# A change to a kernel

A Trainium2 kernel in raw Bass. Each change is traced through the code before it is run; then its result is given, and at the end why.

## The inputs

From the reference program:

~~~python
kernel_name = 'mk_flamingo_gated_d1_seqx_r2_5f55a1'
~~~

The reference program's inputs, by name, type and shape:

~~~text
x: float32 [8, 512, 512]
ctx_1024: float32 [8, 512, 512]
g_xattn: float32 [1]
g_ffn: float32 [1]
L0_xattn_wqg: float32 [512]
L0_xattn_bqg: float32 [512]
L0_xattn_wkg: float32 [512]
L0_xattn_bkg: float32 [512]
L0_xattn_wvg: float32 [512]
L0_xattn_bvg: float32 [512]
L0_xattn_wql: float32 [512]
L0_xattn_bql: float32 [512]
L0_xattn_wkl: float32 [512]
L0_xattn_bkl: float32 [512]
L0_xattn_wvl: float32 [512]
L0_xattn_bvl: float32 [512]
L0_xattn_wp: float32 [512]
L0_xattn_bp: float32 [512]
L0_ffn_w1: float32 [2048, 512]
L0_ffn_b1: float32 [2048]
L0_ffn_w2: float32 [512, 2048]
L0_ffn_b2: float32 [512]
~~~

## The kernel

This version passes the check below.

~~~python
from contextlib import ExitStack
import concourse.bass as bass
from concourse import mybir
P = 128
F32 = mybir.dt.float32
BF16 = mybir.dt.bfloat16
ALU = mybir.AluOpType
ACT = mybir.ActivationFunctionType
AX = mybir.AxisListType
RMAX = bass.bass_isa.ReduceOp.max
EPS = 1e-5
QP = 127.0
MIN_RANGE = 1e-6
MAGIC = 12582912.0
def gated_xattn_ffn(nc, x, ctx, ctxT, gates, cols, bp, b2, wk, bk_blocks, wk_blocks, bq_rows, w1T, w2T, out):
    B, N, D = x.shape
    HID = w1T.shape[1]
    NH = D // P
    NT = N // P
    KH = HID // P
    T = B * NT
    SCALE = float(D) ** -0.5
    PIECES = 8
    PW = NH * HID // PIECES
    SLOTS = 3
    CH = 4
    CW = KH // CH * N
    SPILLED = B - SLOTS
    HEAD = P + 1
    assert (B, N, D, HID) == (8, 512, 512, 2048)
    x_v = x.rearrange("b (p i) d -> b p i d", i=NT)
    ctx_v = ctx.rearrange("b (p i) d -> b p i d", i=NT)
    out_v = out.rearrange("b (p i) d -> b p i d", i=NT)
    w1_v = w1T.rearrange("(k p) (a n) -> p k a n", p=P, a=PIECES // NH)
    w2_v = w2T.rearrange("(q k p) n -> q p k n", p=P, q=PIECES)
    spill = nc.dram_tensor("spilled_hidden", (SPILLED * CH, P, CW), F32, kind="Internal").ap()
    with ExitStack() as es:
        def sb(name, shape, dt):
            return es.enter_context(nc.sbuf_tensor(name, shape, dt))
        def sem(name):
            return es.enter_context(nc.semaphore(name))
        X = sb("X", [P, B, NT, D], F32)
        w1q = sb("w1q", [P, NH * HID], BF16)
        w2q = sb("w2q", [P, KH * D], BF16)
        ring = sb("ring", [P, SLOTS * CH, CW], F32)
        mid = sb("mid", [P, 3072], F32)
        ident = sb("ident", [P, P], F32)
        identb = sb("identb", [P, P], BF16)
        colv = sb("colv", [P, 9 * NH + KH], F32)
        tg = sb("tg", [P, 2], F32)
        st = sb("st", [P, NT, 6], F32)
        ln = sb("ln", [P, 5, NT], F32)
        ve1 = sb("ve1", [P, NT], F32)
        nmean1 = sb("nmean1", [P, NT], F32)
        rstd1 = sb("rstd1", [P, NT], F32)
        nmr1 = sb("nmr1", [P, NT], F32)
        half = sb("half", [P, T], F32)
        acol = sb("acol", [P, 2 * NH], F32)
        nbq = sb("nbq", [P, 2 * NH], F32)
        wp2 = sb("wp2", [P, 2 * NH], F32)
        pfence = sb("pfence", [P, 1], F32)
        fence = sb("fence", [P, 1], F32)
        mx = sb("mx", [P, 2 * NH], F32)
        nb = sb("nb", [P, 2 * NH], F32)
        Z = sb("Z", [P, 2 * NH], F32)
        rZ = sb("rZ", [P, 2 * NH], F32)
        rw = sb("rw", [P, 2 * NH], F32)
        sums = sb("sums", [P, T], F32)
        nmean = sb("nmean", [P, T], F32)
        ssq = sb("ssq", [P, T], F32)
        mxd = sb("mxd", [P, T], F32)
        rstd = sb("rstd", [P, T], F32)
        hmax = sb("hmax", [P, B * CH], F32)
        bias1 = sb("bias1", [P, KH], F32)
        sc = sb("sc", [P, 24], F32)
        (W1MAX, W1ALL, SW1, ISW1, W2MAX, W2ALL, SW2, ISW2, XMAX, XALL, XROOT, SX, ISX, S1,
         HMAX, HALL, SH, ISH, S2, PHALF) = (sc[:, i:i + 1] for i in range(20))
        w1max4, w2max4 = hmax[:, 0:4], hmax[:, 4:8]
        flat = ring[:, :, :].rearrange("p c n -> p (c n)")
        place = [0]
        def cut(n):
            place[0] += n
            assert place[0] <= 2 * CH * CW
            return flat[:, place[0] - n:place[0]]
        k_sb = [cut(NT * NH * HEAD).rearrange("p (i h e) -> p i h e", i=NT, h=NH) for _ in range(2)]
        cT_sb = [cut(NT * D).rearrange("p (h i n) -> p h i n", h=NH, i=NT) for _ in range(2)]
        q_sb = cut(NT * D).rearrange("p (i h d) -> p i h d", i=NT, h=NH)
        sq_sb = cut(NT * D).rearrange("p (i d) -> p i d", i=NT)
        S_sb = cut(2 * D).rearrange("p (j e) -> p j e", e=P)
        E_sb = cut(2 * D).rearrange("p (j e) -> p j e", e=P)
        dg_sb = cut(2 * D).rearrange("p (j e) -> p j e", e=P)
        M_sb = cut(D).rearrange("p (h e) -> p h e", h=NH)
        L_sb = cut(P)
        ones = cut(P)
        sel = cut(40)
        w_stage = flat[:, 2 * CH * CW:]
        w2f = w2q[:, :].bitcast(F32)
        Tn_sb = w2f[:, 0:1024].rearrange("p (j e) -> p j e", e=P)
        W2o = w2f[:, 1024:2048].rearrange("p (j e) -> p j e", e=P)
        bvb = w2f[:, 2048:3072].rearrange("p (j e) -> p j e", e=P)
        c_sb = w2f[:, 3072:3584]
        Tl_sb = w2f[:, 3584:4096].rearrange("p (h e) -> p h e", h=NH)
        wk_rows = w2f[:, 0:1024].rearrange("p (j e) -> p j e", e=P)
        Rh = mid[:, 0:1024]
        wkm = mid[:, 1024:2048]
        ksum = mid[:, 2048:2560].rearrange("p (h e) -> p h e", h=NH)
        bpt = mid[:, 2560:3072]
        xqT = mid[:, :].bitcast(BF16).rearrange("p (s k n) -> p s k n", s=SLOTS, k=NH)
        b2t = mid[:, 0:512]
        hq = w1q[:, :].rearrange("p (c k n) -> p c k n", c=CH, n=N)
        WQ, BQ, WV, BV = \
            [[colv[:, (4 * g + c) * NH:(4 * g + c + 1) * NH] for g in range(2)] for c in range(4)]
        WP = colv[:, 8 * NH:9 * NH]
        B1 = colv[:, 9 * NH:9 * NH + KH]
        PS = es.enter_context(nc.psum_tensor("PS", [P, 8, 512], F32))
        psG = PS[:, 0:2, 0:2 * HEAD].rearrange("p a (h e) -> p a h e", h=2)
        psR = PS[:, 0:2, :].rearrange("p a (h e) -> p (a h) e", e=P)
        psT = PS[:, 2:4, :].rearrange("p a (h e) -> p (a h) e", e=P)
        psK = PS[0:40, 4, :]
        psA = PS[0:8, 4, 0:P]
        psC = PS[:, 4, :]
        O_BANK = [5, 6, 7, 5]
        psX = PS[:, 4:6, :].bitcast(BF16).rearrange("p a (k n) -> p (a k) n", n=N)
        cols_in, gates_in, wk_in, bp_in, blocks_in, b2_in = (sem(n) for n in
            ("cols_in", "gates_in", "wk_in", "bp_in", "blocks_in", "b2_in"))
        x_in = [sem(f"x_in{s}") for s in range(2)]
        k_in = [sem(f"k_in{s}") for s in range(2)]
        cT_in = [sem(f"cT_in{s}") for s in range(2)]
        w1_in = sem("w1_in")
        w2_in = sem("w2_in")
        zeroed = sem("zeroed")
        ident_ready = sem("ident_ready")
        consts = sem("consts")
        tanh_ready = sem("tanh_ready")
        setup = sem("setup")
        bn_done, ln_step, ln1_done, pow_done, nmr_done = (sem(n) for n in
            ("bn_done", "ln_step", "ln1_done", "pow_done", "nmr_done"))
        q_done, ks_step, g_done, sk_done, rh_done = (sem(n) for n in
            ("q_done", "ks_step", "g_done", "sk_done", "rh_done"))
        a_step, aT_done, L_done, r_done = (sem(n) for n in ("a_step", "aT_done", "L_done", "r_done"))
        gw_done, s_done, nb_done, exp_done = (sem(n) for n in ("gw_done", "s_done", "nb_done", "exp_done"))
        rz_done, rw_done, dg_done, t_done, tn_done, tl_done = (sem(n) for n in
            ("rz_done", "rw_done", "dg_done", "t_done", "tn_done", "tl_done"))
        m_done, c_done, csb_done, xc_done = (sem(n) for n in ("m_done", "c_done", "csb_done", "xc_done"))
        o_done, x2_done, nm_done, sq_done, mxd_done = (sem(n) for n in
            ("o_done", "x2_done", "nm_done", "sq_done", "mxd_done"))
        fence_done, ve_done, rstd_done = (sem(n) for n in ("fence_done", "ve_done", "rstd_done"))
        w1_step, w1y_done, w1q_done = (sem(n) for n in ("w1_step", "w1y_done", "w1q_done"))
        w1_all, w2_all, x_all, h_all = (sem(n) for n in ("w1_all", "w2_all", "x_all", "h_all"))
        w2_step, w2y_done, w2q_done = (sem(n) for n in ("w2_step", "w2y_done", "w2q_done"))
        xs_step, xs_pow, scales = (sem(n) for n in ("xs_step", "xs_pow", "scales"))
        y_done, xq_done, xT_done, xqT_done = (sem(n) for n in ("y_done", "xq_done", "xT_done", "xqT_done"))
        h_done, gelu_done, hm_done = (sem(n) for n in ("h_done", "gelu_done", "hm_done"))
        spilled = [sem(f"spilled{s}") for s in range(SLOTS)]
        back_in = [[sem(f"back_in{s}_{c}") for c in range(CH)] for s in range(SLOTS)]
        hs_step, hscale = sem("hs_step"), sem("hscale")
        b2_done, xb_done, hy_done, hq_done = (sem(n) for n in ("b2_done", "xb_done", "hy_done", "hq_done"))
        hq_used = [sem(f"hq_used{c}") for c in range(CH)]
        out_done, stored = sem("out_done"), sem("stored")
        def loads(b, s):
            return (b - s) * 8 + 16
        def on(b):
            return not isinstance(b, int) or 0 <= b < B
        def wait(eng, semaphore, n):
            if not isinstance(n, int) or n > 0:
                eng.wait_ge(semaphore, n)
        def steps(eng, body):
            for b in range(-2, 2):
                body(b, b % 2)
            with eng.Fori(0, (B - 4) // 2) as j:
                for s in range(2):
                    body(2 * j + 2 + s, s)
            for b in range(B - 2, B + 2):
                body(b, b % 2)
        def groups(eng, body):
            with eng.Fori(0, B // SLOTS) as j:
                for s in range(SLOTS):
                    body(SLOTS * j + s, s, j, False)
            for g in range(B // SLOTS * SLOTS, B):
                body(g, g % SLOTS, g // SLOTS, g == B - 1)
        def positions(eng, body):
            with eng.Fori(0, 2) as j:
                for k in range(SLOTS):
                    body(SLOTS * j + k, j * -SPILLED + (SPILLED + k), (SPILLED + k) % SLOTS, j,
                         j if k % 2 == 0 else j * -1 + 1)
            for p in range(2 * SLOTS, B):
                body(p, (p + SPILLED) % B, (p + SPILLED) % SLOTS, p // SLOTS, p % 2)
        block = es.enter_context(nc.Block())
        @block.sync
        def _(sp):
            def load_x(b, s):
                wait(sp, bn_done, 4 * (b - 1))
                sp.dma_start(X[:, b, :, :], x_v[b]).then_inc(x_in[s], 16)
            def load_k(b, s):
                wait(sp, ks_step, 3 * (b - 1))
                wait(sp, g_done, b - 1)
                sp.dma_start(k_sb[s][:, :, :, 0:P],
                             ctx_v[b].rearrange("p i (h e) -> p i h e", h=NH)).then_inc(k_in[s], 16)
            def load_cT(b, s):
                wait(sp, o_done, 4 * (b - 1))
                sp.dma_start(cT_sb[s], ctxT[b]).then_inc(cT_in[s], 16)
            def load_w2(q):
                sp.wait_ge(w1q_done, q + 1)
                sp.dma_start(w_stage[:, bass.ds(q * PW, PW)].rearrange("p (k n) -> p k n", n=D),
                             w2_v[q]).then_inc(w2_in, 16)
            load_x(0, 0)
            load_k(0, 0)
            load_x(1, 1)
            load_k(1, 1)
            load_cT(0, 0)
            for k in range(NH):
                sp.dma_start(w_stage.rearrange("p (k a n) -> p k a n", k=NH, n=PW)[:, k], w1_v[:, k]).then_inc(w1_in, 16)
            load_cT(1, 1)
            load_x(2, 0)
            load_k(2, 0)
            load_x(3, 1)
            def refill(b, s):
                load_cT(b, s)
                if on(b + 1):
                    load_k(b + 1, 1 - s)
                if on(b + 2):
                    load_x(b + 2, s)
                load_w2(b - 2)
            with sp.Fori(0, (B - 4) // 2) as j:
                for s in range(2):
                    refill(2 * j + 2 + s, s)
            for b in range(B - 2, B):
                refill(b, b % 2)
            for q in range(B - 2, B):
                load_w2(q)
            for g in range(SPILLED):
                for c in range(CH):
                    sp.wait_ge(gelu_done, KH * g + (c + 1) * KH // CH)
                    sp.dma_start(spill[g * CH + c], ring[:, (g % SLOTS) * CH + c, :]).then_inc(spilled[g % SLOTS], 16)
            for p in range(B):
                if p + SLOTS < B:
                    g, s = (p + SLOTS + SPILLED) % B, (p + SPILLED) % SLOTS
                    for c in range(CH):
                        sp.wait_ge(hq_done, CH * p + c + 1)
                        if p == 0 and c == 0:
                            for n in range(SLOTS):
                                sp.wait_ge(spilled[n], 16 * CH * len(range(n, SPILLED, SLOTS)))
                        sp.dma_start(ring[:, s * CH + c, :], spill[g * CH + c]).then_inc(back_in[s][c], 16)
                if p >= 1:
                    g = (p - 1 + SPILLED) % B
                    sp.wait_ge(out_done, NT * (p + 1))
                    sp.dma_start(out_v[g], X[:, g, :, :]).then_inc(stored, 16)
            g = (B - 1 + SPILLED) % B
            for i in range(NT):
                sp.wait_ge(out_done, NT * B + i + 1)
                sp.dma_start(out_v[g, :, i, :], X[:, g, i, :]).then_inc(stored, 16)
            sp.wait_ge(stored, 16 * (B - 1 + NT))
        @block.gpsimd
        def _(pool):
            nc.gpsimd.memset(ident[:, :], 0.0).then_inc(zeroed, 1)
            nc.gpsimd.memset(L_sb[0:40, :], 0.0).then_inc(zeroed, 1)
            nc.gpsimd.memset(Rh[0:40, :], 0.0).then_inc(zeroed, 1)
            nc.gpsimd.memset(sel[:, 0:32], 0.0)
            nc.gpsimd.memset(sel[:, 32:40], 1.0)
            nc.gpsimd.memset(ones, 1.0)
            nc.gpsimd.memset(half[:, :], -0.5)
            nc.gpsimd.memset(PHALF, 0.5)
            for s in range(2):
                nc.gpsimd.memset(k_sb[s][:, :, :, P:HEAD], 1.0).then_inc(consts, 1)
            pool.wait_ge(zeroed, 3)
            nc.gpsimd.affine_select(out=ident[:, :], in_=ident[:, :], compare_op=ALU.not_equal, fill=1.0, base=0,
                                    pattern=[[-1, P]], channel_multiplier=1).then_inc(ident_ready, 1)
            def diagonals(b):
                wait(pool, t_done, b)
                pool.wait_ge(rw_done, b + 1)
                nc.gpsimd.tensor_tensor(pfence[:, :], half[:, 0:1], half[:, 0:1], ALU.add).then_inc(fence_done, 1)
                for j in range(2 * NH):
                    nc.gpsimd.tensor_scalar(dg_sb[:, j, :], ident[:, :], rw[:, j:j + 1], 1.0,
                                            ALU.mult, ALU.mult).then_inc(dg_done, 1)
            def add_row(b):
                pool.wait_ge(csb_done, b + 1)
                nc.gpsimd.tensor_tensor(X[:, b, :, :], X[:, b, :, :],
                                        c_sb.rearrange("p (i d) -> p i d", i=1).to_broadcast([P, NT, D]),
                                        ALU.add).then_inc(xc_done, 1)
            def rstd_x(b):
                pool.wait_ge(ln1_done, 2 * b + 2)
                wait(pool, q_done, 4 * b)
                wait(pool, fence_done, b - 1)
                nc.gpsimd.tensor_tensor(rstd1[:, :], ve1[:, :], half[:, 0:NT], ALU.pow).then_inc(pow_done, 1)
                pool.wait_ge(pow_done, b + 1)
                nc.gpsimd.tensor_tensor(nmr1[:, :], nmean1[:, :], rstd1[:, :], ALU.mult).then_inc(nmr_done, 1)
            def key_sum(b, s):
                pool.wait_ge(k_in[s], loads(b, s))
                wait(pool, sk_done, b)
                k = k_sb[s]
                nc.gpsimd.tensor_tensor(ksum, k[:, 0, :, 0:P], k[:, 1, :, 0:P], ALU.add).then_inc(ks_step, 1)
                for i in range(2, NT):
                    pool.wait_ge(ks_step, 3 * b + i - 1)
                    nc.gpsimd.tensor_tensor(ksum, ksum, k[:, i, :, 0:P], ALU.add).then_inc(ks_step, 1)
            def rstd_out(b):
                pool.wait_ge(ve_done, b + 1)
                nc.gpsimd.tensor_tensor(rstd[:, bass.ds(4 * b, 4)], ssq[:, bass.ds(4 * b, 4)], half[:, 0:4],
                                        ALU.pow).then_inc(rstd_done, 1)
            def step(b, s):
                if on(b):
                    diagonals(b)
                if on(b - 1):
                    add_row(b - 1)
                if on(b + 2):
                    rstd_x(b + 2)
                    key_sum(b + 2, s)
                if isinstance(b, int) and b == -1:
                    pool.wait_ge(ident_ready, 1)
                    pool.wait_ge(w1_step, 5)
                    nc.gpsimd.partition_all_reduce(W1ALL, W1MAX, P, RMAX).then_inc(w1_all, 1)
                if on(b - 2):
                    rstd_out(b - 2)
            steps(pool, step)
            pool.wait_ge(xs_step, 3)
            nc.gpsimd.partition_all_reduce(XALL, XMAX, P, RMAX).then_inc(x_all, 1)
            pool.wait_ge(x_all, 1)
            nc.gpsimd.tensor_tensor(XROOT, XALL, PHALF, ALU.pow).then_inc(xs_pow, 1)
            pool.wait_ge(w2_step, 5)
            nc.gpsimd.partition_all_reduce(W2ALL, W2MAX, P, RMAX).then_inc(w2_all, 1)
            pool.wait_ge(w2_step, 7)
            pool.wait_ge(mxd_done, B)
            for n, q in enumerate((3, 2, 0, 1)):
                w = w_stage[:, q * CW:(q + 1) * CW]
                nc.gpsimd.tensor_scalar(w, w, ISW2, MAGIC, ALU.mult, ALU.add).then_inc(w2y_done, 1)
                pool.wait_ge(w2y_done, n + 1)
                nc.gpsimd.tensor_scalar(w2q[:, q * CW:(q + 1) * CW], w, -MAGIC, 1.0,
                                        ALU.add, ALU.mult).then_inc(w2q_done, 1)
            pool.wait_ge(hs_step, 1)
            nc.gpsimd.partition_all_reduce(HALL, HMAX, P, RMAX).then_inc(h_all, 1)
            pool.wait_ge(b2_done, 1)
            def position(p, g, s, turn, par):
                xg = X[:, g, :, :]
                nc.gpsimd.tensor_tensor(xg, xg, b2t.rearrange("p (i d) -> p i d", i=1).to_broadcast([P, NT, D]),
                                        ALU.add).then_inc(xb_done, 1)
            positions(pool, position)
        @block.scalar
        def _(act):
            act.dma_start(colv[:, :], cols).then_inc(cols_in, 16)
            act.dma_start(tg[:, :], gates.to_broadcast([P, 2])).then_inc(gates_in, 16)
            act.dma_start(wk_rows.rearrange("p j e -> p (j e)"), wk.to_broadcast([P, 2 * D])).then_inc(wk_in, 16)
            act.dma_start(bpt, bp.to_broadcast([P, D])).then_inc(bp_in, 16)
            act.wait_ge(zeroed, 3)
            act.dma_start(Rh[0:8, :], bk_blocks).then_inc(blocks_in, 16)
            act.dma_start(wkm[32:40, :], wk_blocks).then_inc(blocks_in, 16)
            act.dma_start(L_sb[32:40, :], bq_rows).then_inc(blocks_in, 16)
            act.wait_ge(gates_in, 16)
            nc.scalar.activation(tg[:, :], tg[:, :], ACT.Tanh).then_inc(tanh_ready, 1)
            def squares(b):
                wait(act, mxd_done, b)
                act.wait_ge(nm_done, b + 1)
                for i in range(NT):
                    nc.scalar.activation(sq_sb[:, i, :], X[:, b, i, :], ACT.Square,
                                         bias=nmean[:, bass.ds(4 * b + i, 1)],
                                         accum_out=ssq[:, bass.ds(4 * b + i, 1)]).then_inc(sq_done, 1)
            def quantise_w1(q):
                w = w_stage[:, bass.ds(q * PW, PW)]
                nc.scalar.activation(w, w, ACT.Copy, scale=ISW1, bias=MAGIC).then_inc(w1y_done, 1)
                act.wait_ge(w1y_done, q + 1)
                nc.scalar.activation(w1q[:, bass.ds(q * PW, PW)], w, ACT.Copy, bias=-MAGIC).then_inc(w1q_done, 1)
            def weights_out(b):
                wait(act, c_done, b)
                wait(act, m_done, 4 * b)
                act.wait_ge(t_done, b + 1)
                nc.scalar.activation(Tn_sb[:, 0:NH, :], psT[:, 0:NH, :], ACT.Copy).then_inc(tn_done, 1)
            def local_out(b):
                for h in range(NH):
                    nc.scalar.activation(Tl_sb[:, h, :], psT[:, NH + h, :], ACT.Copy,
                                         scale=WV[1][:, h:h + 1]).then_inc(tl_done, 1)
                nc.scalar.activation(Tn_sb[:, NH:, :], psT[:, NH:, :], ACT.Copy).then_inc(tn_done, 1)
            def left_rows(b):
                act.wait_ge(aT_done, b + 1)
                wait(act, r_done, b)
                nc.scalar.activation(L_sb[0:8, :], psA, ACT.Copy).then_inc(L_done, 1)
            def normalise(b):
                act.wait_ge(nmr_done, b + 1)
                wait(act, g_done, b)
                for i in range(NT):
                    nc.scalar.activation(q_sb[:, i].rearrange("p h d -> p (h d)"), X[:, b, i, :], ACT.Identity,
                                         scale=rstd1[:, i:i + 1], bias=nmr1[:, i:i + 1]).then_inc(q_done, 1)
            def exponentials(b):
                wait(act, t_done, b)
                wait(act, rz_done, b)
                act.wait_ge(nb_done, b + 1)
                for j in range(2 * NH):
                    nc.scalar.activation(E_sb[:, j, :], S_sb[:, j, :], ACT.Exp, scale=SCALE, bias=nb[:, j:j + 1],
                                         accum_out=Z[:, j:j + 1]).then_inc(exp_done, 1)
            def step(b, s):
                if on(b - 2):
                    squares(b - 2)
                if on(b):
                    if isinstance(b, int) and b == 0:
                        act.wait_ge(w1_step, 7)
                    quantise_w1(b)
                    weights_out(b)
                if on(b + 1):
                    left_rows(b + 1)
                if on(b):
                    local_out(b)
                if on(b + 2):
                    normalise(b + 2)
                if on(b + 1):
                    exponentials(b + 1)
            steps(act, step)
            act.wait_ge(t_done, B)
            act.wait_ge(scales, 1)
            def group(g, s, turn, last):
                act.wait_ge(spilled[s], 16 * CH * turn)
                for h in range(KH):
                    c = h // (KH // CH)
                    if h == 0 and s == 0:
                        act.wait_ge(hm_done, CH * SLOTS * turn)
                    if h == 0 and s > 0:
                        act.wait_ge(hm_done, (turn * SLOTS) * CH)
                    if s == 2 and h == 0:
                        act.wait_ge(w2q_done, 4)
                    act.wait_ge(h_done, KH * g + h + 1)
                    nc.scalar.activation(ring[:, s * CH + c, (h % CH) * N:(h % CH + 1) * N], PS[:, h % 4, :], ACT.Gelu,
                                         scale=S1, bias=bias1[:, h:h + 1]).then_inc(gelu_done, 1)
            groups(act, group)
            act.wait_ge(h_done, KH * B)
            act.dma_start(b2t, b2.to_broadcast([P, D])).then_inc(b2_in, 16)
            act.wait_ge(hscale, 1)
            def position(p, g, s, turn, par):
                for c in range(CH):
                    act.wait_ge(back_in[s][c], 16 * turn)
                    r = ring[:, s * CH + c, :]
                    nc.scalar.activation(r, r, ACT.Copy, scale=ISH, bias=MAGIC).then_inc(hy_done, 1)
            positions(act, position)
        @block.vector
        def _(dve):
            V = nc.vector
            dve.sem_inc(out_done, NT)
            dve.wait_ge(cols_in, 16)
            dve.wait_ge(consts, 2)
            dve.wait_ge(wk_in, 16)
            for g in range(2):
                for h in range(NH):
                    j = NH * g + h
                    V.tensor_scalar(W2o[:, j, :], wk_rows[:, j, :], WQ[g][:, h:h + 1], None, ALU.mult)
                    V.tensor_scalar(bvb[:, j, :], ones, BV[g][:, h:h + 1], None, ALU.mult)
                V.tensor_scalar(nbq[:, NH * g:NH * g + NH], BQ[g], float(N), None, ALU.mult)
            dve.wait_ge(tanh_ready, 1)
            for g in range(2):
                V.tensor_scalar(wp2[:, NH * g:NH * g + NH], WP, 2.0, tg[:, 0:1], ALU.mult, ALU.mult)
            dve.wait_ge(bp_in, 16)
            V.tensor_scalar(bpt, bpt, tg[:, 0:1], None, ALU.mult)
            dve.wait_ge(ident_ready, 1)
            V.tensor_copy(identb[:, :], ident[:, :]).then_inc(setup, 1)
            def statistics(b, s):
                dve.wait_ge(x_in[s], loads(b, s))
                for i in range(NT):
                    V.bn_stats(st[:, i, :], X[:, b, i, :]).then_inc(bn_done, 1)
                wait(dve, nmr_done, b)
                dve.wait_ge(bn_done, 4 * b + 4)
                V.tensor_tensor(ln[:, 0], st[:, :, 1], st[:, :, 4], ALU.add).then_inc(ln_step, 1)
                V.tensor_tensor(ln[:, 1], st[:, :, 1], st[:, :, 4], ALU.subtract).then_inc(ln_step, 1)
                V.tensor_tensor(ln[:, 2], st[:, :, 2], st[:, :, 5], ALU.add).then_inc(ln_step, 1)
                dve.wait_ge(ln_step, 5 * b + 3)
                V.tensor_tensor(ln[:, 3], ln[:, 1], ln[:, 1], ALU.mult).then_inc(ln_step, 1)
                V.tensor_scalar(ln[:, 4], ln[:, 2], 1.0 / D, EPS, ALU.mult, ALU.add).then_inc(ln_step, 1)
                V.tensor_scalar(nmean1[:, :], ln[:, 0], -0.5, None, ALU.mult).then_inc(ln1_done, 1)
                dve.wait_ge(ln_step, 5 * b + 5)
                V.scalar_tensor_tensor(ve1[:, :], ln[:, 3], 0.25, ln[:, 4], ALU.mult, ALU.add).then_inc(ln1_done, 1)
            def key_rows(b):
                dve.wait_ge(sk_done, b + 1)
                wait(dve, r_done, b)
                V.tensor_tensor(Rh[32:40, :].rearrange("p (a n) -> p a n", a=2),
                                PS[32:40, 4:5, :].to_broadcast([8, 2, D]),
                                wkm[32:40, :].rearrange("p (a n) -> p a n", a=2), ALU.mult).then_inc(rh_done, 1)
            def columns(b):
                dve.wait_ge(g_done, b + 1)
                wait(dve, aT_done, b)
                for g in range(2):
                    V.tensor_tensor(acol[:, NH * g:NH * g + NH].rearrange("p (a h) -> p a h", a=2), psG[:, :, :, P],
                                    WQ[g].rearrange("p (a h) -> p a h", a=2), ALU.mult).then_inc(a_step, 1)
                dve.wait_ge(a_step, 3 * b + 2)
                V.tensor_tensor(acol[:, :], acol[:, :], nbq[:, :], ALU.add).then_inc(a_step, 1)
            def products(b):
                wait(dve, exp_done, 8 * b)
                for g in range(2):
                    V.tensor_tensor(S_sb[:, NH * g:NH * g + NH, :].rearrange("p (a h) e -> p a h e", a=2),
                                    psG[:, :, :, 0:P],
                                    W2o[:, NH * g:NH * g + NH, :].rearrange("p (a h) e -> p a h e", a=2),
                                    ALU.mult).then_inc(gw_done, 1)
            def scores(b):
                dve.wait_ge(r_done, b + 1)
                dve.wait_ge(gw_done, 3 * b + 2)
                V.tensor_copy(fence[:, :], nbq[:, 0:1]).then_inc(gw_done, 1)
                for j in range(2 * NH):
                    V.tensor_tensor_reduce(S_sb[:, j, :], S_sb[:, j, :], psR[:, j, :], 1.0, -3.0e38, ALU.add, ALU.max,
                                           mx[:, j:j + 1]).then_inc(s_done, 1)
                dve.wait_ge(s_done, 8 * b + 8)
                V.tensor_scalar(nb[:, :], mx[:, :], -SCALE, None, ALU.mult).then_inc(nb_done, 1)
            def largest_square(b):
                dve.wait_ge(sq_done, 4 * b + 4)
                V.tensor_reduce(mxd[:, bass.ds(4 * b, 4)], sq_sb, AX.X, ALU.max).then_inc(mxd_done, 1)
                V.tensor_scalar(ssq[:, bass.ds(4 * b, 4)], ssq[:, bass.ds(4 * b, 4)], 1.0 / D, EPS,
                                ALU.mult, ALU.add).then_inc(ve_done, 1)
            def w1_max():
                dve.wait_ge(w1_in, 16 * NH)
                for k in range(NH):
                    V.tensor_reduce(w1max4[:, k:k + 1], w_stage[:, k * HID:(k + 1) * HID], AX.X, ALU.max,
                                    apply_absolute_value=True).then_inc(w1_step, 1)
                dve.wait_ge(w1_step, 4)
                V.tensor_reduce(W1MAX, w1max4, AX.X, ALU.max).then_inc(w1_step, 1)
            def w1_scale():
                dve.wait_ge(w1_all, 1)
                V.tensor_scalar(SW1, W1ALL, MIN_RANGE, 1.0 / QP, ALU.max, ALU.mult).then_inc(w1_step, 1)
                dve.wait_ge(w1_step, 6)
                V.reciprocal(ISW1, SW1).then_inc(w1_step, 1)
            def weights(b):
                dve.wait_ge(exp_done, 8 * b + 8)
                V.reciprocal(rZ[:, :], Z[:, :]).then_inc(rz_done, 1)
                wait(dve, dg_done, 8 * b)
                dve.wait_ge(rz_done, b + 1)
                V.tensor_tensor(rw[:, :], rZ[:, :], wp2[:, :], ALU.mult).then_inc(rw_done, 1)
            def add_product(b, tiles):
                for i in tiles:
                    dve.wait_ge(xc_done, b + 1)
                    dve.wait_ge(o_done, 4 * b + i + 1)
                    V.scalar_tensor_tensor(X[:, b, i, :], PS[:, O_BANK[i], :], 1.0, X[:, b, i, :], ALU.mult, ALU.add,
                                           accum_out=sums[:, bass.ds(4 * b + i, 1)]).then_inc(x2_done, 1)
            def means(b):
                dve.wait_ge(x2_done, 4 * b + 4)
                V.tensor_scalar(nmean[:, bass.ds(4 * b, 4)], sums[:, bass.ds(4 * b, 4)],
                                -1.0 / D, None, ALU.mult).then_inc(nm_done, 1)
            def constant_row(b):
                wait(dve, xc_done, b)
                dve.wait_ge(c_done, b + 1)
                V.tensor_tensor(c_sb, psC, bpt, ALU.add).then_inc(csb_done, 1)
            def value_weights(b):
                wait(dve, o_done, 4 * b)
                dve.wait_ge(tn_done, 2 * b + 2)
                for h in range(NH):
                    V.scalar_tensor_tensor(M_sb[:, h, :], Tn_sb[:, h, :], WV[0][:, h:h + 1], Tl_sb[:, h, :],
                                           ALU.mult, ALU.add).then_inc(m_done, 1)
            def step(b, s):
                if on(b):
                    weights(b)
                if on(b + 2):
                    statistics(b + 2, s)
                if on(b + 1):
                    columns(b + 1)
                    key_rows(b + 1)
                    products(b + 1)
                if on(b - 2):
                    largest_square(b - 2)
                if on(b + 1):
                    scores(b + 1)
                if on(b - 1):
                    add_product(b - 1, range(NT - 1))
                if on(b):
                    constant_row(b)
                if on(b - 1):
                    add_product(b - 1, range(NT - 1, NT))
                    means(b - 1)
                if on(b):
                    value_weights(b)
                if isinstance(b, int) and b == -1:
                    w1_max()
                    w1_scale()
            steps(dve, step)
            dve.wait_ge(ve_done, B)
            V.reciprocal(sums[:, :], ssq[:, :]).then_inc(xs_step, 1)
            dve.wait_ge(mxd_done, B)
            dve.wait_ge(xs_step, 1)
            V.tensor_tensor(mxd[:, :], mxd[:, :], sums[:, :], ALU.mult).then_inc(xs_step, 1)
            dve.wait_ge(xs_step, 2)
            V.tensor_reduce(XMAX, mxd[:, :], AX.X, ALU.max).then_inc(xs_step, 1)
            def w2_max(k):
                dve.wait_ge(w2_in, 16 * PIECES)
                V.tensor_reduce(w2max4[:, k:k + 1], w_stage[:, k * CW:(k + 1) * CW], AX.X, ALU.max,
                                apply_absolute_value=True).then_inc(w2_step, 1)
            w2_max(0)
            w2_max(1)
            dve.wait_ge(xs_pow, 1)
            dve.wait_ge(rstd_done, B)
            V.tensor_scalar(SX, XROOT, MIN_RANGE, 1.0 / QP, ALU.max, ALU.mult).then_inc(xs_step, 1)
            dve.wait_ge(xs_step, 4)
            V.reciprocal(ISX, SX).then_inc(xs_step, 1)
            V.tensor_tensor(S1, SX, SW1, ALU.mult).then_inc(xs_step, 1)
            dve.wait_ge(xs_step, 6)
            V.tensor_scalar(rstd[:, :], rstd[:, :], ISX, None, ALU.mult).then_inc(xs_step, 1)
            V.tensor_scalar(bias1[:, :], B1, S1, None, ALU.mult).then_inc(scales, 1)
            def quantise_x(g, s, turn):
                if not (isinstance(g, int) and g == 0):
                    dve.wait_ge(spilled[s], 16 * CH * turn)
                if s == 2:
                    dve.wait_ge(w2q_done, 2)
                dve.wait_ge(xs_step, 7)
                yt = ring[:, s * CH + 3, :].rearrange("p (i d) -> p i d", i=NT)
                xq = ring[:, s * CH + 2, 0:CW // 2].bitcast(BF16)
                for i in range(NT):
                    V.tensor_scalar(yt[:, i, :], X[:, g, i, :],
                                    nmean[:, bass.ds(4 * g + i, 1)], rstd[:, bass.ds(4 * g + i, 1)],
                                    ALU.add, ALU.mult).then_inc(y_done, 1)
                dve.wait_ge(y_done, 4 * g + 4)
                V.tensor_scalar(xq, yt.rearrange("p i d -> p (i d)"), MAGIC, MAGIC, ALU.add,
                                ALU.subtract).then_inc(xq_done, 1)
            def evacuate(g, s):
                dve.wait_ge(xT_done, g + 1)
                V.tensor_copy(xqT[:, s], psX).then_inc(xqT_done, 1)
            def group_max(g, s, c):
                dve.wait_ge(gelu_done, KH * g + (c + 1) * KH // CH)
                V.tensor_reduce(hmax[:, bass.ds(CH * g + c, 1)], ring[:, s * CH + c, :], AX.X, ALU.max,
                                apply_absolute_value=True).then_inc(hm_done, 1)
            quantise_x(0, 0, 0)
            evacuate(0, 0)
            w2_max(2)
            w2_max(3)
            dve.wait_ge(w2_step, 4)
            V.tensor_reduce(W2MAX, w2max4, AX.X, ALU.max).then_inc(w2_step, 1)
            dve.wait_ge(w2_all, 1)
            V.tensor_scalar(SW2, W2ALL, MIN_RANGE, 1.0 / QP, ALU.max, ALU.mult).then_inc(w2_step, 1)
            dve.wait_ge(w2_step, 6)
            V.reciprocal(ISW2, SW2).then_inc(w2_step, 1)
            def group(g, s, turn, last):
                if not last:
                    quantise_x(g + 1, (s + 1) % SLOTS, turn + (s + 1) // SLOTS)
                group_max(g, s, 0)
                group_max(g, s, 1)
                if not last:
                    evacuate(g + 1, (s + 1) % SLOTS)
                group_max(g, s, 2)
                group_max(g, s, 3)
            groups(dve, group)
            dve.wait_ge(hm_done, B * CH)
            V.tensor_reduce(HMAX, hmax[:, :], AX.X, ALU.max).then_inc(hs_step, 1)
            dve.wait_ge(h_all, 1)
            V.tensor_scalar(SH, HALL, MIN_RANGE, 1.0 / QP, ALU.max, ALU.mult).then_inc(hs_step, 1)
            dve.wait_ge(hs_step, 2)
            V.reciprocal(ISH, SH).then_inc(hscale, 1)
            V.scalar_tensor_tensor(S2, SH, SW2, tg[:, 1:2], ALU.mult, ALU.mult).then_inc(hs_step, 1)
            dve.wait_ge(hs_step, 3)
            dve.wait_ge(b2_in, 16)
            V.tensor_scalar(b2t, b2t, S2, None, ALU.mult).then_inc(b2_done, 1)
            def finish(p, g, par):
                dve.wait_ge(xb_done, p + 1)
                dve.wait_ge(hq_used[CH - 1], p + 1)
                for i in range(NT):
                    xi = X[:, g, i, :]
                    V.scalar_tensor_tensor(xi, PS[:, par * NT + i, :], S2, xi,
                                           ALU.mult, ALU.add).then_inc(out_done, 1)
            def chunk(p, s, c):
                dve.wait_ge(hy_done, CH * p + c + 1)
                dve.wait_ge(hq_used[c], p)
                V.tensor_scalar(hq[:, c].rearrange("p k n -> p (k n)"), ring[:, s * CH + c, :], MAGIC, None,
                                ALU.subtract).then_inc(hq_done, 1)
            for c in range(CH - 1):
                chunk(0, SPILLED % SLOTS, c)
            def position(p, g, s, turn, par):
                chunk(p, s, CH - 1)
                if not (isinstance(p, int) and p == B - 1):
                    for c in range(CH - 1):
                        chunk(p + 1, (s + 1) % SLOTS, c)
                finish(p, g, par)
            positions(dve, position)
        @block.tensor
        def _(pe):
            pe.wait_ge(setup, 1)
            pe.wait_ge(blocks_in, 48)
            def gram(b, s):
                pe.wait_ge(k_in[s], loads(b, s))
                wait(pe, s_done, 8 * b)
                pe.wait_ge(q_done, 4 * b + 4)
                for h in range(NH):
                    for i in range(NT):
                        mm = nc.tensor.matmul(psG[:, h // 2, h % 2, :], q_sb[:, i, h, :], k_sb[s][:, i, h, :],
                                              start=(i == 0), stop=(i == NT - 1))
                mm.then_inc(g_done, 1)
            def key_sums(b):
                wait(pe, csb_done, b - 1)
                pe.wait_ge(ks_step, 3 * b + 3)
                nc.tensor.matmul(psK, sel, ksum.rearrange("p h e -> p (h e)"), start=True, stop=True).then_inc(sk_done, 1)
            def normalised(b):
                pe.wait_ge(dg_done, 8 * b + 8)
                wait(pe, tn_done, 2 * b)
                for j in range(2 * NH):
                    mm = nc.tensor.matmul(psT[:, j, :], E_sb[:, j, :], dg_sb[:, j, :], start=True, stop=True)
                mm.then_inc(t_done, 1)
            def turn_columns(b):
                pe.wait_ge(rh_done, b + 1)
                pe.wait_ge(a_step, 3 * b + 3)
                nc.tensor.transpose(psA, acol[:, :], ident[:, :]).then_inc(aT_done, 1)
            def rank_terms(b):
                pe.wait_ge(L_done, b + 1)
                pe.wait_ge(gw_done, 3 * b + 2)
                for g in range(2):
                    mm = nc.tensor.matmul(PS[:, g, :], L_sb[0:40, :], Rh[0:40, g * D:(g + 1) * D],
                                          start=True, stop=True)
                mm.then_inc(r_done, 1)
            def constant_row(b):
                pe.wait_ge(tn_done, 2 * b + 2)
                for h in range(NH):
                    for g in range(2):
                        mm = nc.tensor.matmul(psC[:, h * P:(h + 1) * P], bvb[:, NH * g + h, :],
                                              Tn_sb[:, NH * g + h, :], start=(g == 0), stop=(g == 1))
                mm.then_inc(c_done, 1)
            def value_product(b, s, tiles):
                pe.wait_ge(cT_in[s], loads(b, s))
                pe.wait_ge(m_done, 4 * b + 4)
                for i in tiles:
                    if i == 0:
                        wait(pe, x2_done, 4 * b)
                    if i == 3:
                        pe.wait_ge(x2_done, 4 * b + 1)
                    for h in range(NH):
                        mm = nc.tensor.matmul(PS[:, O_BANK[i], h * P:(h + 1) * P], cT_sb[s][:, h, i, :], M_sb[:, h, :],
                                              start=True, stop=True)
                    mm.then_inc(o_done, 1)
            def step(b, s):
                if on(b + 1):
                    gram(b + 1, 1 - s)
                    key_sums(b + 1)
                if on(b):
                    normalised(b)
                if on(b + 1):
                    turn_columns(b + 1)
                if on(b - 1):
                    value_product(b - 1, 1 - s, range(1))
                if on(b + 1):
                    rank_terms(b + 1)
                if on(b - 1):
                    value_product(b - 1, 1 - s, range(1, NT - 1))
                if on(b):
                    constant_row(b)
                if on(b - 1):
                    value_product(b - 1, 1 - s, range(NT - 1, NT))
            steps(pe, step)
            def transposes(g, s):
                pe.wait_ge(xqT_done, g)
                pe.wait_ge(xq_done, g + 1)
                xq = ring[:, s * CH + 2, 0:CW // 2].bitcast(BF16).rearrange("p (i k d) -> p i k d", i=NT, k=NH)
                for k in range(NH):
                    for i in range(NT):
                        mm = nc.tensor.transpose(psX[:, k, i * P:(i + 1) * P], xq[:, i, k, :], identb[:, :])
                mm.then_inc(xT_done, 1)
            w1v = w1q[:, :].rearrange("p (k n) -> p k n", k=NH)
            pe.wait_ge(w1q_done, PIECES)
            transposes(0, 0)
            def group(g, s, turn, last):
                pe.wait_ge(xqT_done, g + 1)
                for h in range(KH):
                    if h == 3 * KH // 4 and not last:
                        transposes(g + 1, (s + 1) % SLOTS)
                    if h >= 4:
                        pe.wait_ge(gelu_done, KH * g + h - 3)
                    elif not (isinstance(g, int) and g == 0):
                        pe.wait_ge(gelu_done, KH * g)
                    for k in range(NH):
                        mm = nc.tensor.matmul(PS[:, h % 4, :], w1v[:, k, h * P:(h + 1) * P], xqT[:, s, k, :],
                                              start=(k == 0), stop=(k == NH - 1))
                    mm.then_inc(h_done, 1)
            groups(pe, group)
            w2v = w2q[:, :].rearrange("p (k n) -> p k n", k=KH)
            pe.wait_ge(w2q_done, 4)
            pe.wait_ge(gelu_done, KH * B)
            def position(p, g, s, turn, par):
                pe.wait_ge(out_done, NT * p)
                for c in range(CH):
                    pe.wait_ge(hq_done, CH * p + c + 1)
                    for k in range(KH // CH):
                        kk = c * (KH // CH) + k
                        for i in range(NT):
                            mm = nc.tensor.matmul(PS[:, par * NT + i, :],
                                                  hq[:, c, k, i * P:(i + 1) * P], w2v[:, kk, :],
                                                  start=(kk == 0), stop=(kk == KH - 1))
                    mm.then_inc(hq_used[c], 1)
            positions(pe, position)
_OUT = ((8, 512, 512), "float32")
def kernel(**inputs):
    import numpy as np
    import concourse.bacc as bacc
    from concourse import mybir as mb
    from concourse.bass_utils import run_bass_kernel_spmd as run
    v = {n: np.asarray(a) for n, a in inputs.items()}
    B, N, D = v["x"].shape
    NH = D // P
    def vec(n):
        return v["L0_xattn_" + n]
    def col(a):
        return a.reshape(-1, P).T
    def blocks(a, c):
        m = np.zeros((2 * NH, 2, NH, P), np.float32)
        for g, w in enumerate((a, c)):
            for h in range(NH):
                m[NH * g + h, g, h, :] = w.reshape(NH, P)[h]
        return m.reshape(2 * NH, 2 * D)
    arrays = {
        "x": v["x"],
        "ctx": v["ctx_1024"],
        "ctxT": v["ctx_1024"].reshape(B, P, N // P, NH, P).transpose(0, 4, 3, 2, 1),
        "gates": np.concatenate([v["g_xattn"], v["g_ffn"]]).reshape(1, 2),
        "cols": np.concatenate([col(vec(n)) for n in ("wqg", "bqg", "wvg", "bvg", "wql", "bql", "wvl", "bvl", "wp")]
                               + [col(v["L0_ffn_b1"])], axis=1),
        "bp": vec("bp").reshape(1, D),
        "b2": v["L0_ffn_b2"].reshape(1, D),
        "wk": np.concatenate([vec("wkg"), vec("wkl")]).reshape(1, 2 * D),
        "bk_blocks": blocks(vec("bkg"), vec("bkl")),
        "wk_blocks": blocks(vec("wkg"), vec("wkl")),
        "bq_rows": np.concatenate([vec("bqg").reshape(NH, P), vec("bql").reshape(NH, P)]),
        "w1T": v["L0_ffn_w1"].T,
        "w2T": v["L0_ffn_w2"].T,
    }
    arrays = {f"in_{n}": np.ascontiguousarray(a) for n, a in arrays.items()}
    nc = bacc.Bacc("TRN2", target_bir_lowering=False, num_devices=1)
    args = [nc.dram_tensor(n, a.shape, mb.dt.from_np(a.dtype), kind="ExternalInput").ap() for n, a in arrays.items()]
    args.append(nc.dram_tensor("out_0", _OUT[0], mb.dt.from_np(np.dtype(_OUT[1])), kind="ExternalOutput").ap())
    gated_xattn_ffn(nc, *args)
    r = run(nc, [arrays], core_ids=[0])
    return r.results[0]["out_0"]
~~~

## The check

Each version is built for the chip and then run in the instruction-level simulator with its race detector on. The run must end, and the outputs must be finite and agree with the reference within bounds. A version can fail by a data race, a semaphore race, a deadlock, NaN or inf, wrong values, a read of memory that it has not written, or a refusal by the build. The simulator fills memory that was never written with NaN and refuses most reads of bytes that still belong to an earlier tile.

## Change 1, to the kernel above

~~~diff
--- before.py
+++ after.py
@@ -207,26 +207,24 @@
             load_k(0, 0)
             load_x(1, 1)
             load_k(1, 1)
+            load_x(2, 0)
             load_cT(0, 0)
+            load_x(3, 1)
+            load_k(2, 0)
             for k in range(NH):
                 sp.dma_start(w_stage.rearrange("p (k a n) -> p k a n", k=NH, n=PW)[:, k], w1_v[:, k]).then_inc(w1_in, 16)
-            load_cT(1, 1)
-            load_x(2, 0)
-            load_k(2, 0)
-            load_x(3, 1)
-            def refill(b, s):
-                load_cT(b, s)
-                if on(b + 1):
-                    load_k(b + 1, 1 - s)
-                if on(b + 2):
-                    load_x(b + 2, s)
-                load_w2(b - 2)
             with sp.Fori(0, (B - 4) // 2) as j:
                 for s in range(2):
-                    refill(2 * j + 2 + s, s)
-            for b in range(B - 2, B):
-                refill(b, b % 2)
-            for q in range(B - 2, B):
+                    load_k(2 * j + s + 3, 1 - s)
+                    load_x(2 * j + s + 4, s)
+                    load_cT(2 * j + s + 1, 1 - s)
+            load_k(B - 1, 1)
+            load_cT(B - 3, 1)
+            for q in range(PIECES):
+                if q == 2:
+                    load_cT(B - 2, 0)
+                if q == 4:
+                    load_cT(B - 1, 1)
                 load_w2(q)
             for g in range(SPILLED):
                 for c in range(CH):
@@ -304,12 +302,13 @@
                 if on(b + 2):
                     rstd_x(b + 2)
                     key_sum(b + 2, s)
-                if isinstance(b, int) and b == -1:
-                    pool.wait_ge(ident_ready, 1)
+                if isinstance(b, int) and b == 0:
                     pool.wait_ge(w1_step, 5)
                     nc.gpsimd.partition_all_reduce(W1ALL, W1MAX, P, RMAX).then_inc(w1_all, 1)
                 if on(b - 2):
                     rstd_out(b - 2)
+            pool.wait_ge(consts, 2)
+            pool.wait_ge(ident_ready, 1)
             steps(pool, step)
             pool.wait_ge(xs_step, 3)
             nc.gpsimd.partition_all_reduce(XALL, XMAX, P, RMAX).then_inc(x_all, 1)
@@ -388,9 +387,6 @@
                 if on(b - 2):
                     squares(b - 2)
                 if on(b):
-                    if isinstance(b, int) and b == 0:
-                        act.wait_ge(w1_step, 7)
-                    quantise_w1(b)
                     weights_out(b)
                 if on(b + 1):
                     left_rows(b + 1)
@@ -400,6 +396,10 @@
                     normalise(b + 2)
                 if on(b + 1):
                     exponentials(b + 1)
+                if on(b - 1):
+                    if isinstance(b, int) and b == 1:
+                        act.wait_ge(w1_step, 7)
+                    quantise_w1(b - 1)
             steps(act, step)
             act.wait_ge(t_done, B)
             act.wait_ge(scales, 1)
@@ -430,22 +430,6 @@
         def _(dve):
             V = nc.vector
             dve.sem_inc(out_done, NT)
-            dve.wait_ge(cols_in, 16)
-            dve.wait_ge(consts, 2)
-            dve.wait_ge(wk_in, 16)
-            for g in range(2):
-                for h in range(NH):
-                    j = NH * g + h
-                    V.tensor_scalar(W2o[:, j, :], wk_rows[:, j, :], WQ[g][:, h:h + 1], None, ALU.mult)
-                    V.tensor_scalar(bvb[:, j, :], ones, BV[g][:, h:h + 1], None, ALU.mult)
-                V.tensor_scalar(nbq[:, NH * g:NH * g + NH], BQ[g], float(N), None, ALU.mult)
-            dve.wait_ge(tanh_ready, 1)
-            for g in range(2):
-                V.tensor_scalar(wp2[:, NH * g:NH * g + NH], WP, 2.0, tg[:, 0:1], ALU.mult, ALU.mult)
-            dve.wait_ge(bp_in, 16)
-            V.tensor_scalar(bpt, bpt, tg[:, 0:1], None, ALU.mult)
-            dve.wait_ge(ident_ready, 1)
-            V.tensor_copy(identb[:, :], ident[:, :]).then_inc(setup, 1)
             def statistics(b, s):
                 dve.wait_ge(x_in[s], loads(b, s))
                 for i in range(NT):
@@ -496,14 +480,14 @@
                 V.tensor_reduce(mxd[:, bass.ds(4 * b, 4)], sq_sb, AX.X, ALU.max).then_inc(mxd_done, 1)
                 V.tensor_scalar(ssq[:, bass.ds(4 * b, 4)], ssq[:, bass.ds(4 * b, 4)], 1.0 / D, EPS,
                                 ALU.mult, ALU.add).then_inc(ve_done, 1)
-            def w1_max():
+            def w1_max(chunks):
                 dve.wait_ge(w1_in, 16 * NH)
-                for k in range(NH):
+                for k in chunks:
                     V.tensor_reduce(w1max4[:, k:k + 1], w_stage[:, k * HID:(k + 1) * HID], AX.X, ALU.max,
                                     apply_absolute_value=True).then_inc(w1_step, 1)
+            def w1_scale():
                 dve.wait_ge(w1_step, 4)
                 V.tensor_reduce(W1MAX, w1max4, AX.X, ALU.max).then_inc(w1_step, 1)
-            def w1_scale():
                 dve.wait_ge(w1_all, 1)
                 V.tensor_scalar(SW1, W1ALL, MIN_RANGE, 1.0 / QP, ALU.max, ALU.mult).then_inc(w1_step, 1)
                 dve.wait_ge(w1_step, 6)
@@ -534,11 +518,30 @@
                 for h in range(NH):
                     V.scalar_tensor_tensor(M_sb[:, h, :], Tn_sb[:, h, :], WV[0][:, h:h + 1], Tl_sb[:, h, :],
                                            ALU.mult, ALU.add).then_inc(m_done, 1)
+            def weight_constants():
+                dve.wait_ge(cols_in, 16)
+                dve.wait_ge(consts, 2)
+                dve.wait_ge(wk_in, 16)
+                for g in range(2):
+                    for h in range(NH):
+                        j = NH * g + h
+                        V.tensor_scalar(W2o[:, j, :], wk_rows[:, j, :], WQ[g][:, h:h + 1], None, ALU.mult)
+                        V.tensor_scalar(bvb[:, j, :], ones, BV[g][:, h:h + 1], None, ALU.mult)
+                    V.tensor_scalar(nbq[:, NH * g:NH * g + NH], BQ[g], float(N), None, ALU.mult)
+                dve.wait_ge(tanh_ready, 1)
+                for g in range(2):
+                    V.tensor_scalar(wp2[:, NH * g:NH * g + NH], WP, 2.0, tg[:, 0:1], ALU.mult, ALU.mult)
+                dve.wait_ge(bp_in, 16)
+                V.tensor_scalar(bpt, bpt, tg[:, 0:1], None, ALU.mult)
+                dve.wait_ge(ident_ready, 1)
+                V.tensor_copy(identb[:, :], ident[:, :]).then_inc(setup, 1)
             def step(b, s):
                 if on(b):
                     weights(b)
                 if on(b + 2):
                     statistics(b + 2, s)
+                if isinstance(b, int) and b == -2:
+                    weight_constants()
                 if on(b + 1):
                     columns(b + 1)
                     key_rows(b + 1)
@@ -557,7 +560,9 @@
                 if on(b):
                     value_weights(b)
                 if isinstance(b, int) and b == -1:
-                    w1_max()
+                    w1_max(range(0, 2))
+                if isinstance(b, int) and b == 0:
+                    w1_max(range(2, NH))
                     w1_scale()
             steps(dve, step)
             dve.wait_ge(ve_done, B)
~~~

### Trace

1. The diff, in order.
 - SP prologue: `load_x(2, 0)`, `load_x(3, 1)`, `load_k(2, 0)` move ahead of the w1 loads. `load_cT(1, 1)` leaves the prologue.
 - SP loop: `refill` becomes `load_k(2 * j + s + 3, 1 - s)`, `load_x(2 * j + s + 4, s)`, `load_cT(2 * j + s + 1, 1 - s)`. A tail holds k7, cT5, and the w2 pieces with cT6 and cT7 among them.
 - Pool: W1 all-reduce moves from step -1 to step 0. `consts` and `ident_ready` waits go before `steps`.
 - ACT: `quantise_w1(b)` mid-step becomes `quantise_w1(b - 1)` at the end of the step, and the `w1_step` 7 wait moves from step 0 to step 1.
 - DVE: the constants become `weight_constants()` after `statistics(0)`. `w1_max` is split over steps -1 and 0. The W1MAX reduce moves into `w1_scale`, now in step 0.

2. SP indices. The loop has j = 0, 1 and s = 0, 1, so with b = 2j + s = 0..3 it loads k3..k6, x4..x7, cT1..cT4. The prologue gives x0..x3, k0..k2, cT0. The tail gives k7, cT5, cT6 at q = 2, cT7 at q = 4. Every load occurs once. Parity: k(b+3) goes to 1-s, x(b+4) to s, cT(b+1) to 1-s, all equal to index mod 2.

3. Can two loads on one semaphore fill each other's count? x2 waits `bn_done` 4, which follows the DVE wait on x0. x3 waits 8. k2 waits `ks_step` 3 and `g_done` 1, so k0 had landed and both its readers are done. cT2 waits `o_done` 4, after cT0's product. cT1 takes a slot with no earlier user, and its symbolic wait is `o_done` >= 0, which is met. For trip b = 2, k5 waits `ks_step` 12 and `g_done` 4, so k3 is free. At the end cT7 waits `o_done` 24, after product 5, the last reader of slot 1. The Trainium skill on DMA warns that in-flight DMAs sharing a semaphore can pass a wait early; here the second is never issued until the first was consumed. The four w1 loads share `w1_in`, but the only wait is for all 64.

4. Can SP's order stall? First trips: x3 needs `bn_done` 8, from `statistics(1)` in DVE step -1, which needs x1 and `nmr_done` 1. k2 needs gram 0, which needs `setup`, k0 and `q_done` 4. None of these needs w1. DVE's step -1 wait on `w1_in` comes at the end of that step, after both conditions can be met, so w1 issues.
 Middle: trip b waits on `g_done` b+2 (PE step b, first item), `bn_done` 4(b+3) (DVE step b), `o_done` 4b (PE step b, last item). What it supplies is used by Pool step b+1 and PE step b+2 (k and cT) and DVE step b+2 (x). Each supply needs only earlier or equal step numbers than its use minus one.
 PE step b itself uses k(b+1) and cT(b-1), both from trip b-2, so no circle appears.

5. Tail: k7 waits `g_done` 6 (PE step 4) and is used by Pool step 5. cT5 waits `o_done` 16 (PE step 4), used in PE step 6. Then w2 pieces 0 and 1 need `w1q_done` 1, 2 (ACT steps 1, 2). cT6 waits `o_done` 20 (PE step 5) and is used in step 7. Pieces 2 and 3 need `w1q_done` 3, 4 from ACT steps 3, 4. cT7 waits `o_done` 24 (PE step 6), used in step 8. Piece 7 needs `w1q_done` 8, ACT step 8. ACT step 8 requires nothing of w2, so there is no loop.

6. Pool's new place for the W1 reduce. `pool.wait_ge(w1_step, 5)` is at step 0, after `key_sum(2)`. DVE reaches 5 at the end of step 0: two chunks in step -1, two in step 0, then `dve.wait_ge(w1_step, 4)` and the W1MAX reduce. Does DVE step 0 need anything Pool does after that wait? It needs `exp_done` 8 (ACT step -1), `nmr_done` 2 (Pool step -1), `r_done` 2, `c_done` 1 and `tn_done` 2. The last three pass through `dg_done` 8, from Pool `diagonals(0)`, which precedes the wait. Pool's own step 0 needs `rw_done` 1 and `ln1_done` 6, both early in DVE step 0, `q_done` 8 from ACT step -1, `sk_done` 2 from PE step 0, and k2. DVE then waits `w1_all` 1, which Pool gives. Counts continue 6 and 7 as before.

7. Removed ordering around Pool constants. Formerly DVE waited `consts` 2 before any `ln1_done`, so Pool's `half` read in `rstd_x(0)` was ordered through DVE. `statistics(0)` now runs without that wait. Is `half` read unordered? `pool.wait_ge(consts, 2)` stands before `steps(pool, step)`; `consts` is raised by the two last memsets, after `half` in program order. `ident`, read in `diagonals(0)`, is covered by `pool.wait_ge(ident_ready, 1)`. The Trainium skill on GPSIMD says core k serves the same 16 partitions of every instruction, so `half`'s elementwise read stays on the writing core as well.

8. Readers of the DVE constants. `nbq`, `W2o` and `wp2` are first read in `columns(0)`, `products(0)`, `weights(0)`. `columns(0)` begins with `dve.wait_ge(g_done, 1)`, and gram 0 follows PE's `pe.wait_ge(setup, 1)`, whose increment sits on the last DVE instruction of `weight_constants`. So completion goes round through PE. `bpt` is read later still. `Tn_sb` overlays `wk_rows`; ACT writes it only after `t_done` 1, after `setup`. `colv` reads by ACT in `local_out(0)` are behind the same chain. `sel` and the ones column of `k_sb` are read by PE after `setup`, which follows DVE's `consts` wait.

9. Does `statistics(0)` use anything `weight_constants` made? It reads `X`, `st`, `ln`, writes `nmean1` and `ve1`. No. ACT's `normalise(0)` and Pool's `key_sum(0)` also need only their own loads and the statistics. `ksum` (mid 2048:2560) does not meet `bpt` (2560:3072), `Rh` or `wkm`.

10. ACT quantisation: `on(b - 1)` holds for b = 1..8, giving q = 0..7; the `b == 1` test is in the unrolled first four trips, so the wait for `w1_step` 7 is built. At b = 2..5, `bass.ds` gets symbolic q = 1..4, and `w1y_done` counts to q + 1. The in-place write of `w_stage` follows all DVE reads through `w1_step` 7. The w2 load into piece q (1024 columns) waits `w1q_done` q + 1, after ACT's last read of it. PE waits `w1q_done` 8 before using `w1q`.

11. ACT step 1 blocks on `w1_step` 7 only after `exponentials(2)`. DVE step 0 needs nothing from ACT step 1, so it reaches 7. After ACT step 8, `squares(7)` in step 9 follows; DVE's `mxd_done` 8 and `w2_max` come after that, with all w2 pieces requested.

12. Weighing: the riskiest new access is Pool's `half` read in `rstd_x(0)`, no longer ordered through DVE; `pool.wait_ge(consts, 2)` closes it. The next riskiest is SP's order of k, x and cT loads, closed by the step counts above. Shapes, operands and space are unchanged. No fault is found, so the forecast is that the version passes.

Verdict before the run: it passes the check (chance of passing: 91 in 100).

### Result

The version passed the check.

## Why change 1 passed

A near version failed with a data race:

~~~text
RaceCondition: Single-core race (core 0)
READ(half) without proper synchronization with prior op WRITE(half) which is Pool instruction #11, but this READ is only synchronized with Pool instructions through #7.
Prior Instruction I-284 :  PL Memset out=[dt.float32@half_set:[[32, 128], [1, 32]]] mode=Const constant=3204448256 
Current Instruction I-293 :  PL TensorTensor wait:S[ln1_done]>=2 out=[dt.float32@rstd1_set:[[4, 128], [1, 4]]] in=[dt.float32@ve1_set:[[4, 128], [1, 4]], dt.float32@half_set:[[32, 128], [1, 4]]] op=AluOpType.pow  update:S[pow_done]++1
~~~

From that version to this one:

~~~diff
--- before.py
+++ after.py
@@ -308,4 +308,6 @@
                 if on(b - 2):
                     rstd_out(b - 2)
+            pool.wait_ge(consts, 2)
+            pool.wait_ge(ident_ready, 1)
             steps(pool, step)
             pool.wait_ge(xs_step, 3)
~~~

The weak place is Pool's read of `half` in `rstd_x(0)`. In the kernel before the change DVE ran `dve.wait_ge(consts, 2)` before `statistics(0)`, so `ln1_done` carried the Pool memsets' completion back to Pool. The change moves that DVE wait into `weight_constants()`, after `statistics(0)`. `ln1_done` 2 then no longer implies that `half` was written.

`pool.wait_ge(consts, 2)` before `steps(pool, step)` restores the order. `consts` is raised by the two `k_sb` memsets that follow the `half` memset on Pool.

The near version lacks that wait and the `ident_ready` wait beside it. Its message names this pair: I-284, the Memset of `half`, and I-293, the `pow` that waits only for `ln1_done` 2.

The deciding rule comes from the message: a Pool read needs a semaphore path or an explicit drain after an earlier Pool write of the same bytes, even on the same queue. The GPSIMD page warns only of a read of partitions that a different core wrote. Here both operands start at partition 0 and each core reads its own partitions, so the message is stricter than the page. The effect on a chip is not run. The `ident_ready` wait, moved here from Pool's step -1, covers `ident` for `diagonals(0)`, which `rw_done` 1 also orders through DVE's own `ident_ready` wait; a version lacking that wait alone is not run.

The trace in hindsight. The forecast was right. Step 7 decided it: it found that `half` had lost its order through DVE and closed it with `pool.wait_ge(consts, 2)`, the line the near version lacks. Its remark about cores adds nothing in the checker, which flagged that same pair.

Recounted: x3 waits `bn_done` 8, k5 waits `ks_step` 12 and `g_done` 4, cT7 waits `o_done` 24, and `quantise_w1` covers q = 0 to 7 in trips 1 to 8. The pass settles steps 4 to 6 and 11 on stalls over the reordered loads and the later W1 reduce, for the simulator. No step rested on left-out lines.

To carry over. When a wait moves later on one engine, check whether another engine's same-queue read relied on it indirectly, as Pool's read of a constant relied on DVE's `consts` wait; the checker wants a semaphore path or an explicit drain even between two conflicting Pool instructions.
